# A change to a kernel

A Trainium2 kernel in raw Bass. Each change is traced through the code before it is run; then its result is given, and at the end why.

## The inputs

From the reference program:

~~~python
kernel_name = 'mk_gnn_resnorm_d1_gnn_r32_1f46d2'
_drawn_inputs = setup_inputs
def setup_inputs(seed: int=0):
    np.random.seed(seed)
    _w = jnp.asarray
    def _rec_inputs():
        import jax
        import jax.numpy as jnp
        _gk = jax.random.key(seed)
        x = -0.0003713 + 1 * jax.random.normal(jax.random.fold_in(_gk, 1), (50000, 128), jnp.float32)
        _s = jax.random.randint(jax.random.fold_in(_gk, 2), (25000,), 0, 50000, jnp.int32)
        _d = jax.random.randint(jax.random.fold_in(_gk, 3), (25000,), 0, 50000, jnp.int32)
        _loop = jnp.arange(50000, dtype=jnp.int32)
        src = jnp.concatenate([_s, _d, _loop])
        dst = jnp.concatenate([_d, _s, _loop])
        _o = jnp.argsort(dst, stable=True)
        src = src[_o]
        dst = dst[_o]
        return (x, src, dst)
    x, src, dst = _rec_inputs()
    def _L0_gnn_setup():
        import jax, jax.numpy as jnp
        import numpy as np
        NUM_NODES = 3125
        NUM_EDGES = 50000
        IN_DIM = 128
        OUT_DIM = 128
        key = jax.random.key(seed)
        k_x, k_e, k_ws, k_bs, k_wn, k_bn = jax.random.split(key, 6)
        bound = 1.0 / np.sqrt(IN_DIM)
        return {'x': jax.random.normal(k_x, (NUM_NODES, IN_DIM), dtype=jnp.float32), 'W_self': jax.random.uniform(k_ws, (OUT_DIM, IN_DIM), jnp.float32, -bound, bound), 'b_self': jax.random.uniform(k_bs, (OUT_DIM,), jnp.float32, -bound, bound), 'W_neigh': jax.random.uniform(k_wn, (OUT_DIM, IN_DIM), jnp.float32, -bound, bound), 'b_neigh': jax.random.uniform(k_bn, (OUT_DIM,), jnp.float32, -bound, bound), 'edge_index': jax.random.randint(k_e, (2, NUM_EDGES), 0, NUM_NODES, dtype=jnp.int64)}
    _L0_gnn_all = _L0_gnn_setup()
    _L0_gnn_in = {k: v for k, v in _L0_gnn_all.items() if k in ('W_self', 'b_self', 'W_neigh', 'b_neigh')}
    del _L0_gnn_all
    return {'x': x, 'src': src, 'dst': dst, 'L0_gnn_W_self': _L0_gnn_in['W_self'], 'L0_gnn_b_self': _L0_gnn_in['b_self'], 'L0_gnn_W_neigh': _L0_gnn_in['W_neigh'], 'L0_gnn_b_neigh': _L0_gnn_in['b_neigh']}
def setup_inputs(seed=0):
    import zlib
    import numpy as np
    out = dict(_drawn_inputs(seed))
    spreads = {}
    factors = {}
    for name, (base, spread) in spreads.items():
        noise = np.random.default_rng([zlib.crc32(name.encode()), seed]).standard_normal(out[name].shape)
        drawn = base * np.exp(spread * noise) if base else spread * noise
        out[name] = jnp.asarray(drawn.astype(out[name].dtype))
    for name, factor in factors.items():
        out[name] = (out[name] * factor).astype(out[name].dtype)
    return out
~~~

## The kernel

This version passes the check below. Parts that the changes do not touch are left out, as marked.

~~~python
import numpy as np
import concourse.bass as bass
from concourse import mybir
from contextlib import ExitStack
FP32 = mybir.dt.float32
BF16 = mybir.dt.bfloat16
INT32 = mybir.dt.int32
ALU = mybir.AluOpType
ACT = mybir.ActivationFunctionType
AXIS_X = mybir.AxisListType.X
P = 128
NODES, DIM, EDGES = 50000, 128, 100000
EPS = 1e-5
EDGE_ROWS = 125
EDGE_COLS = EDGES // EDGE_ROWS
BLOCK = 200
BLOCKS = EDGES // BLOCK
BLOCKS_PER_ROW = EDGE_COLS // BLOCK
# ... lines 19 to 22 left out
COLUMNS = 4
SPREAD = 99
ENTRIES = SPREAD * COLUMNS
WINDOW = 312
SHIFT_BITS = 8
# ... lines 28 to 33 stand in the diff
DEEP = 4
# ... lines 35 to 38 left out
PICK_AT = (0, 192, 472)
PICK = 800
LONGEST = WINDOW - P
LAP = 4096
# ... lines 43 to 48 left out
RING = 84
GATHER_SEMS = 8
SUM_BANKS = 3
LOAD = 4
GEN_EDGES = 125
# ... lines 54 to 60 left out
        def sb(name, shape, dtype=FP32):
            return ctx.enter_context(nc.sbuf_tensor(name, shape, dtype))
        def sem(name):
            return ctx.enter_context(nc.semaphore(name))
# ... lines 65 to 81 left out
def build_constants(nc, sb, sem, w_self, b_self, w_neigh, b_neigh):
    k = Constants()
# ... lines 84 to 90 stand in the diff
    k.wn = sb("wn", [P, DIM])
    k.wsum = sb("wsum", [P, DIM])
# ... lines 93 to 96 left out
    k.bs_row = sb("bs_row", [1, DIM])
    k.bn_row = sb("bn_row", [1, DIM])
    k.bias_row = sb("bias_row", [1, 2, DIM])
    k.bias_rest = sb("bias_rest", [1, 2, 2, DIM])
    k.bias_part = sb("bias_part", [1, 3, 2, DIM], BF16)
    k.bias = sb("bias", [BIAS_ROWS, TRIO, DIM], BF16)
    k.row0 = sb("row0", [P, P])
    k.is_row0 = sb("is_row0", [P, 1])
# ... lines 105 to 108 left out
def return_sems(k, sem):
    k.iotas = sem("iotas")
    k.weights_landed = sem("weights_landed")
    k.bn_landed = sem("bn_landed")
    k.consts_made = sem("consts_made")
    k.weights_turned = sem("weights_turned")
    k.weights_copied = sem("weights_copied")
    k.parts_made = sem("parts_made")
    k.parts_landed = sem("parts_landed")
def build_common_case(nc, ctx, k, x, src, dst, out):
    def sb(name, shape, dtype=FP32):
        return ctx.enter_context(nc.sbuf_tensor(name, shape, dtype))
    def sem(name):
        return ctx.enter_context(nc.semaphore(name))
# ... lines 123 to 160 stand in the diff
    chunk_dst = sb("chunk_dst", [P, ENTRIES])
    first_node = sb("first_node", [P, ENTRIES])
    local = sb("local", [P, ENTRIES])
# ... lines 164 to 170 stand in the diff
    expected = sb("expected", [1, TRIOS])
# ... lines 172 to 186 left out
    minus_mean = [sb(f"minus_mean{i}", [P, TRIO]) for i in range(DEEP)]
# ... lines 188 to 211 stand in the diff
    firsts_spread = sem("firsts_spread")
# ... lines 213 to 250 left out
    cleared_at = {lap_read_by(lap): lap for lap in range(LAPS - 1)}
# ... lines 252 to 270 stand in the diff
                sp.dma_start(x_in[tau % DEEP][0:tiles_of(tau)[1], 0:tiles_of(tau)[0], :], rows_of(x, tau)).then_inc(x_landed[tau % DEEP], 16)
# ... lines 272 to 277 left out
            def store_degrees(part, j0, j1):
                sp.wait_ge(degrees_done, part)
                for j in range(j0, j1):
                    sp.dma_start(degrees_dram[j * SPREAD * PARTS:(j + 1) * SPREAD * PARTS, :].rearrange("(p a) n -> p a n", a=PARTS),
                                 degrees[:, j, :].unsqueeze(1).to_broadcast([SPREAD, PARTS, P])).then_inc(degrees_stored, 16)
                sp.wait_ge(degrees_stored, 16 * j1)
            def store(tau):
                tiles, rows = tiles_of(tau)
                sp.wait_ge(result_done, tau + 1)
# ... lines 287 to 300 stand in the diff
                sp.dma_start(k.bias[TRIO * PARTS:BIAS_ROWS, q, :], k.bias_part[:, :, 1, :]).then_inc(k.parts_landed, 16)
# ... lines 302 to 314 left out
            for i in range(DEEP):
# ... lines 316 to 361 stand in the diff
                    pool.wait_ge(gathered[tau % GATHER_SEMS], gathers_upto(tau - GATHER_SEMS))
                if c >= RING:
                    pool.wait_ge(triples_summed, (c - RING) // TRIO + 2)
                nc.gpsimd.indirect_dma_start(ring[:, c % RING, :], None, x,
                                             bass.IndirectOffsetOnAxis(ap=chunk_src[:, c:c + 1], axis=0)
# ... lines 367 to 377 left out
        def _(dve):
            chain = [0]
            def link(ins):
                chain[0] += 1
# ... lines 382 to 509 stand in the diff
                dve.wait_ge(firsts_spread, part)
                link(v.tensor_copy(first_node[:, c0:c1], list_bank[:, 0:c1 - c0]))
                v.tensor_copy(offset_all[:, t0:t1], first_node[0:1, c0:c1:TRIO])
                v.tensor_tensor(carry[:, carry0:carry1], chunk_dst[:, carry0 * TRIO + TRIO - 1:carry1 * TRIO:TRIO],
                                first_node[:, (carry0 + 1) * TRIO:carry1 * TRIO + 1:TRIO], ALU.is_equal)
                link(v.tensor_tensor(local[:, c0:c1].rearrange("p (t q) -> p t q", q=TRIO),
                                     chunk_dst[:, c0:c1].rearrange("p (t q) -> p t q", q=TRIO),
                                     first_node[:, c0:c1:TRIO].unsqueeze(2).to_broadcast([P, t1 - t0, TRIO]), ALU.subtract))
# ... lines 518 to 527 stand in the diff
                dve.wait_ge(fields_turned, part)
                v.tensor_copy(chunk_src[:, c0:c1], list_bank[:, 0:c1 - c0]).then_inc(chunks_known, 1)
                v.tensor_copy(chunk_dst[:, c0:c1], list_bank[:, c1 - c0:2 * (c1 - c0)]).then_inc(chunks_known, 1)
# ... lines 531 to 536 stand in the diff
                firsts = first_node[0:1, 0:TRIOS * TRIO + 1]
                starts = firsts[:, 0:TRIOS * TRIO:TRIO]
                link(v.tensor_tensor(gap[:], firsts[:, 1:CHUNKS + 1], firsts[:, 0:CHUNKS], ALU.subtract))
                count(0, gap[:], LONGEST, ALU.is_gt)
                link(v.tensor_tensor(gap[:, 0:TRIOS - 1], firsts[:, 1:(TRIOS - 1) * TRIO:TRIO], starts[:, 0:TRIOS - 1], ALU.subtract))
                count(1, gap[:, 0:TRIOS - 1], SPANS[1][0], ALU.is_lt)
# ... lines 543 to 556 left out
                v.reduce_sum(checks[0:SPREAD, 3:4], kept_in_tile[:], AXIS_X).then_inc(checks_done, 1)
# ... lines 558 to 563 left out
            def build_picks(tau):
                if tau >= DEEP:
                    dve.wait_ge(triples_summed, tau - DEEP + 1)
                for c in chunks_of(tau):
                    q = c % TRIO
                    lo, hi = SPANS[q]
                    ins = v.tensor_scalar(pick[tau % DEEP][:, PICK_AT[q]:PICK_AT[q] + hi - lo], columns[:, lo:hi],
                                          local[:, c:c + 1], None, ALU.is_equal)
                ins.then_inc(pick_built, 1)
            def residual(tau):
# ... lines 574 to 578 left out
                v.scalar_tensor_tensor(y[tau % DEEP][0:rows, 0:tiles, :],
                                       h_bank[b][0:rows, 0:tiles * DIM].rearrange("p (q d) -> p q d", q=tiles), 0.0,
                                       x_in[tau % DEEP][0:rows, 0:tiles, :], ALU.max, ALU.add).then_inc(y_done, 1)
# ... lines 582 to 588 left out
            def statistics(tau):
# ... lines 590 to 592 left out
                for q in range(tiles):
                    ins = v.bn_stats(stats[b][0:rows, q, :], y[b][0:rows, q, :])
                ins.then_inc(stats_done, 1)
            def aggregate(tau):
# ... lines 597 to 599 left out
                for q in range(tiles):
                    ins = v.bn_aggr(mean_var[b][0:rows, q, :], stats[b][0:rows, q, :])
                ins.then_inc(mean_var_done, 1)
# ... lines 603 to 607 left out
            def scale_mean(tau):
# ... lines 609 to 611 left out
                v.scalar_tensor_tensor(minus_mean[b][0:rows, 0:tiles], mean_var[b][0:rows, 0:tiles, 0], -1.0,
                                       rstd[b][0:rows, 0:tiles], ALU.mult, ALU.mult).then_inc(norm_ready, 1)
            def later_lists(t):
# ... lines 615 to 629 left out
                    degrees_end(1, 2)
# ... lines 631 to 639 stand in the diff
                    degrees_start(2, COLUMNS)
# ... lines 641 to 654 stand in the diff
# ... lines 655 to 658 left out
            degrees_bits(0, 1, range(6, SHIFT_BITS))
# ... lines 660 to 681 left out
# ... lines 682 to 691 stand in the diff
            def turn_x(tau):
# ... lines 693 to 697 left out
                for q in range(tiles):
                    ins = nc.tensor.transpose(xt_bank[b][:, q * P:q * P + rows], x_in[tau % DEEP][0:rows, q, :], k.identity[0:rows, 0:rows])
                ins.then_inc(xt_turned, 1)
            def sum_chunks(tau):
# ... lines 702 to 709 left out
                for c in chunks:
                    q = c % TRIO
                    lo, hi = SPANS[q]
                    ins = mm(sums[:, lo:hi], ring[:, c % RING, :], pick[tau % DEEP][:, PICK_AT[q]:PICK_AT[q] + hi - lo],
                             start=(tau == 0 and q == 0), stop=(c == chunks[-1]), skip_group_check=True)
                ins.then_inc(triples_summed, 1)
            def products(tau):
# ... lines 717 to 726 left out
                for q in range(tiles):
                    h = h_bank[b][0:rows, q * DIM:q * DIM + DIM]
                    at = (tau * TRIO + q) * P % LAP
                    mm(h, x_t[b][:, q, 0:rows], k.wsum_t[:], start=False, stop=False)
                    ins = mm(h, sums_t[:, at:at + rows], k.wn_t[:], start=False, stop=(q == tiles - 1))
                ins.then_inc(h_done, 1)
            def turn_lists(part, j0, j1):
                pe.wait_ge(fields_done, part)
                for a in range(2):
                    for j in range(j0, j1):
                        at = (a * (j1 - j0) + j - j0) * SPREAD
                        ins = nc.tensor.transpose(list_bank[:, at:at + SPREAD], pair_value[:, a, j, :], k.identity[0:SPREAD, 0:SPREAD])
                ins.then_inc(fields_turned, 1)
            def spread_firsts(part, j0, j1):
                pe.wait_ge(chunks_known, 2 * part)
                mm(list_bank[:, 0:(j1 - j0) * SPREAD], k.row0[:], chunk_dst[:, j0 * SPREAD:j1 * SPREAD],
                   start=True, stop=True).then_inc(firsts_spread, 1)
            def later_lists(t):
                if t == 11:
                    turn_lists(2, 1, 2)
                if t == 13:
                    spread_firsts(2, 1, 2)
                if t == 39:
# ... lines 750 to 759 stand in the diff
# ... lines 760 to 767 left out
            mm(list_bank[0:1, 0:4], k.ones[:, 0:1], checks[:], start=True, stop=True).then_inc(checks_summed, 1)
        @block_.scalar
        def _(act):
            for i, w_t in enumerate((k.ws_t, k.wn_t, k.wsum_t)):
                act.wait_ge(k.weights_turned, i + 1)
                nc.scalar.copy(w_t[:], bank[3 + i][:, 0:P]).then_inc(k.weights_copied, 1)
# ... lines 774 to 780 left out
            def place_sums(tau):
                if tau % LOAD == 0:
                    load_offsets(tau)
                at = act.snap(held[tau % LOAD], min_val=0, max_val=LAP - 1)
# ... lines 785 to 797 left out
                nc.scalar.copy(sums_t[:, bass.ds(at, SPAN)], sum_bank[tau % SUM_BANKS][:, 0:SPAN]).then_inc(sums_placed, 1)
# ... lines 799 to 813 left out
            def normalise(tau):
# ... lines 815 to 819 left out
                for q in range(tiles):
                    ins = nc.scalar.activation(result[b][0:rows, q, :], y[b][0:rows, q, :], ACT.Identity,
                                               bias=minus_mean[b][0:rows, q:q + 1], scale=rstd[b][0:rows, q:q + 1])
                ins.then_inc(result_done, 1)
# ... lines 824 to 835 left out
def build_general_case(nc, ctx, k, x, src, dst, out):
    ROW = DIM + 4
    def sb(name, shape, dtype=FP32):
        return ctx.enter_context(nc.sbuf_tensor(name, shape, dtype))
    def sem(name):
        return ctx.enter_context(nc.semaphore(name))
# ... lines 842 to 905 left out
    with nc.Block() as block:
        @block.sync
        def _(sp):
            def program(sp):
                sp.dma_start(bs[:], k.inputs[1].rearrange("(a d) -> a d", a=1).partition_broadcast(P)).then_inc(bs_landed, 16)
# ... lines 911 to 914 left out
                with sp.Fori(0, GEN_STEPS, 1) as s:
                    edges = bass.ds(s * GEN_EDGES, GEN_EDGES)
                    sp.dma_start(dst_line[:], dst[edges].rearrange("(a e) -> a e", a=1).partition_broadcast(GEN_EDGES)).then_inc(step_landed, 16)
                    sp.dma_start(dst_own[:], dst[edges].rearrange("(e a) -> e a", a=1)).then_inc(step_landed, 16)
                    sp.dma_start(src_own[:], src[edges].rearrange("(e a) -> e a", a=1)).then_inc(step_landed, 16)
# ... lines 920 to 955 left out
                    def link(ins):
                        links[0] += 1
                        ins.then_inc(order, 1)
                        dve.wait_ge(order, s * EDGE_LINKS + links[0])
# ... lines 960 to 978 left out
                    def link(ins):
                        links[0] += 1
                        ins.then_inc(order, 1)
                        dve.wait_ge(order, n * TILE_LINKS + (GEN_STEPS * EDGE_LINKS + links[0]))
# ... lines 983 to 995 left out
        def _(pe):
            def program(pe):
                mm = nc.tensor.matmul
# ... lines 999 to 1038 left out
~~~

## The check

Each version is built for the chip and then run in the instruction-level simulator with its race detector on. The run must end, and the outputs must be finite and agree with the reference within bounds. A version can fail by a data race, a semaphore race, a deadlock, NaN or inf, wrong values, a read of memory that it has not written, or a refusal by the build. The simulator fills memory that was never written with NaN and refuses most reads of bytes that still belong to an earlier tile. The race detector takes semaphore waits and drains, with what follows from them, as order. Queue order serves between TensorE's matmuls and transposes, except in the row-tile case below; on another engine it does not order a compute instruction's write after an earlier compute instruction's read, whatever the distance. It also counts as data races, when nothing orders them, two engines on one PSUM bank and 32-partition quadrant, reads included; two matmuls from different row tiles of one tiling mode into one bank and quadrant; and two Pool instructions in which different Q7 cores both read or both write the same 16 partitions, the cores being counted from each operand's start partition. A wait on an engine's compute instruction covers its earlier compute instructions. Most reads of SBUF or PSUM bytes last written under another tensor's name are refused, padding included.

## Change 1, to the kernel above

~~~diff
--- before.py
+++ after.py
@@ -28,6 +28,7 @@
 HIGH_BITS = -(1 << 16)
 PAD = 400
 NO_NODE = 65535
+AT_ONCE = 2
 TRIO = 3
 TRIOS = -(-TILES // TRIO)
 FIRST_TRIOS = SPREAD // TRIO
@@ -84,7 +85,6 @@
     k.column = sb("column", [P, P])
     k.partition = sb("partition", [P, 1])
     k.identity = sb("identity", [P, P])
-    k.before = sb("before", [P, P])
     k.ones = sb("ones", [P, 1])
     k.eps = sb("eps", [P, 1])
     k.ws = sb("ws", [P, DIM])
@@ -123,38 +123,39 @@
     def scratch(name, shape, dtype):
         return nc.dram_tensor(name, shape, dtype, kind="Internal").ap()
     w_self, b_self, w_neigh, b_neigh = k.inputs
-    words_padded = scratch("words_padded", (EDGES + PAD, 1), INT32)
-    kept_upto_dram = scratch("kept_upto_dram", (BLOCKS, BLOCK), FP32)
-    ends_dram = scratch("ends_dram", (1, EDGE_ROWS * 2 * BLOCKS_PER_ROW), FP32)
+    src_padded = scratch("src_padded", (EDGES + PAD, 1), INT32)
+    dst_padded = scratch("dst_padded", (EDGES + PAD, 1), INT32)
     degrees_dram = scratch("degrees_dram", (ENTRIES * PARTS, P), BF16)
     edge_src = sb("edge_src", [EDGE_ROWS, EDGE_COLS], INT32)
     edge_dst = sb("edge_dst", [EDGE_ROWS, EDGE_COLS + 1], INT32)
     flag_a = sb("flag_a", [EDGE_ROWS, EDGE_COLS])
     flag_b = sb("flag_b", [EDGE_ROWS, EDGE_COLS])
-    kept_upto = sb("kept_upto", [EDGE_ROWS, EDGE_COLS])
-    dst_if_kept = sb("dst_if_kept", [EDGE_ROWS, EDGE_COLS], INT32)
-    edge_words = sb("edge_words", [EDGE_ROWS, EDGE_COLS], INT32)
-    pad_words = sb("pad_words", [1, PAD], INT32)
-    rows_before = sb("rows_before", [EDGE_ROWS, 1])
-    ends = sb("ends", [EDGE_ROWS, 2, BLOCKS_PER_ROW])
-    all_ends = sb("all_ends", [SPREAD, EDGE_ROWS, 2, BLOCKS_PER_ROW])
-    below = [sb(f"below{j}", [SPREAD, EDGE_ROWS * BLOCKS_PER_ROW]) for j in range(COLUMNS)]
+    pads = sb("pads", [1, 2, PAD], INT32)
+    end_dst = sb("end_dst", [1, BLOCKS], INT32)
+    end_at = sb("end_at", [1, BLOCKS])
+    ends = sb("ends", [1, 2, BLOCKS])
+    ones_row = sb("ones_row", [1, P])
+    below = [sb(f"below{j}", [SPREAD, BLOCKS]) for j in range(COLUMNS)]
+    dst_ahead = sb("dst_ahead", [SPREAD, COLUMNS, BLOCK])
+    rank_bound = sb("rank_bound", [SPREAD, COLUMNS])
     limit = sb("limit", [SPREAD, COLUMNS])
     counts = sb("counts", [SPREAD, 2, COLUMNS])
     block = sb("block", [SPREAD, 2, COLUMNS])
     block_index = sb("block_index", [SPREAD, 2, COLUMNS], INT32)
     in_block = sb("in_block", [SPREAD, 2, COLUMNS])
-    kept_block = sb("kept_block", [SPREAD, COLUMNS, BLOCK])
-    dst_block = sb("dst_block", [SPREAD, COLUMNS, BLOCK], INT32)
+    dst_block = sb("dst_block", [SPREAD, 2, COLUMNS, BLOCK], INT32)
     place = sb("place", [SPREAD, 2, COLUMNS])
     place_index = sb("place_index", [SPREAD, 2, COLUMNS], INT32)
     checks = sb("checks", [P, 4])
     check_sums = sb("check_sums", [1, 4])
     check_all = sb("check_all", [1, 1])
-    window = [sb(f"window{i}", [SPREAD, COLUMNS, WINDOW], INT32) for i in range(2)]
-    low = sb("low", [SPREAD, COLUMNS, WINDOW], INT32)
-    moves = sb("moves", [SPREAD, COLUMNS, WINDOW], INT32)
-    first_low = sb("first_low", [SPREAD, COLUMNS])
+    src_window = sb("src_window", [SPREAD, COLUMNS, WINDOW], INT32)
+    dst_window = sb("dst_window", [SPREAD, COLUMNS, WINDOW + 1], INT32)
+    tile_dst = sb("tile_dst", [SPREAD, COLUMNS, WINDOW + 1], INT32)
+    words = [sb(f"words{i}", [SPREAD, AT_ONCE, WINDOW], INT32) for i in range(2)]
+    flag = sb("flag", [SPREAD, AT_ONCE, WINDOW])
+    moves = sb("moves", [SPREAD, AT_ONCE, WINDOW], INT32)
+    first_dst = sb("first_dst", [SPREAD, COLUMNS])
     pair_field = sb("pair_field", [SPREAD, 2, COLUMNS, P], INT32)
     pair_value = sb("pair_value", [SPREAD, 2, COLUMNS, P])
     chunk_src = sb("chunk_src", [P, ENTRIES], INT32)
@@ -164,7 +165,6 @@
     carry = sb("carry", [P, TRIOS])
     offset_all = sb("offset_all", [1, ENTRIES // TRIO], INT32)
     offsets = sb("offsets", [1, ENTRIES // TRIO + LOAD], INT32)
-    tile_window = [sb(f"tile_window{i}", [SPREAD, COLUMNS, WINDOW], INT32) for i in range(2)]
     raw_at = sb("raw_at", [SPREAD, WINDOW])
     kept_in_tile = sb("kept_in_tile", [SPREAD, COLUMNS])
     degrees = sb("degrees", [SPREAD, COLUMNS, P], BF16)
@@ -188,24 +188,20 @@
     result = [sb(f"result{i}", [P, TRIO, DIM]) for i in range(DEEP)]
     bank = [ctx.enter_context(nc.psum_tensor(f"bank{i}", [P, 512], FP32)) for i in range(8)]
     sum_bank, xt_bank, h_bank, list_bank = bank[0:3], bank[3:5], bank[5:7], bank[7]
+    ends_bank = bank[0:2]
     edges_landed = sem("edges_landed")
     next_landed = sem("next_landed")
     next_set = sem("next_set")
     pads_set = sem("pads_set")
     padded_stored = sem("padded_stored")
-    row_counts = sem("row_counts")
-    rows_summed = sem("rows_summed")
-    upto_done = sem("upto_done")
-    upto_stored = sem("upto_stored")
-    ends_done = sem("ends_done")
-    ends_stored = sem("ends_stored")
     ends_landed = sem("ends_landed")
+    ends_known = sem("ends_known")
+    ends_spread = sem("ends_spread")
     blocks_found = sem("blocks_found")
     block_landed = [sem(f"block_landed{i}") for i in range(2 * COLUMNS)]
     places_found = sem("places_found")
     window_landed = [sem(f"window_landed{i}") for i in range(COLUMNS)]
     tile_window_landed = [sem(f"tile_window_landed{i}") for i in range(COLUMNS)]
-    words_done = sem("words_done")
     fields_done = sem("fields_done")
     fields_turned = sem("fields_turned")
     chunks_known = sem("chunks_known")
@@ -252,19 +248,19 @@
     with nc.Block() as block_:
         @block_.sync
         def _(sp):
-            sp.dma_start(edge_src[:], src.rearrange("(p e) -> p e", p=EDGE_ROWS)).then_inc(edges_landed, 16)
-            sp.dma_start(edge_dst[:, 0:EDGE_COLS], dst.rearrange("(p e) -> p e", p=EDGE_ROWS)).then_inc(edges_landed, 16)
-            sp.wait_ge(next_set, 1)
-            sp.dma_start(edge_dst[0:EDGE_ROWS - 1, EDGE_COLS:EDGE_COLS + 1],
-                         dst.rearrange("(p e) -> p e", p=EDGE_ROWS)[1:EDGE_ROWS, 0:1],
-                         allow_slow_non_contiguous=True).then_inc(next_landed, 16)
+            sp.dma_start(end_dst[:], dst.rearrange("(b e) -> b e", e=BLOCK)[:, BLOCK - 1:BLOCK].rearrange("b o -> o b"),
+                         allow_slow_non_contiguous=True).then_inc(ends_landed, 16)
+            for padded, edges in ((dst_padded, dst), (src_padded, src)):
+                sp.dma_start(padded[0:EDGES, :].rearrange("(p e) o -> p (e o)", p=EDGE_ROWS),
+                             edges.rearrange("(p e) -> p e", p=EDGE_ROWS)).then_inc(padded_stored, 16)
+            sp.wait_ge(pads_set, 2)
+            for a, padded in enumerate((src_padded, dst_padded)):
+                sp.dma_start(padded[EDGES:EDGES + PAD, :].rearrange("e o -> o e"), pads[:, a, :]).then_inc(padded_stored, 16)
             sp.dma_start(k.ws[:], w_self).then_inc(k.weights_landed, 16)
             sp.dma_start(k.wn[:], w_neigh).then_inc(k.weights_landed, 16)
             sp.dma_start(k.bs_row[:], b_self.rearrange("(a d) -> a d", a=1)).then_inc(k.weights_landed, 16)
             sp.dma_start(k.bn_row[:], b_neigh.rearrange("(a d) -> a d", a=1)).then_inc(k.weights_landed, 16)
             sp.dma_start(k.bn[:], b_neigh.rearrange("(a d) -> a d", a=1).partition_broadcast(P)).then_inc(k.bn_landed, 16)
-            sp.wait_ge(pads_set, 1)
-            sp.dma_start(words_padded[EDGES:EDGES + PAD, :].rearrange("e o -> o e"), pad_words[:]).then_inc(padded_stored, 16)
             def load_x(tau):
                 if tau >= DEEP:
                     sp.wait_ge(y_done, tau - DEEP + 1)
@@ -287,14 +283,12 @@
                 sp.dma_start(rows_of(out, tau), result[tau % DEEP][0:rows, 0:tiles, :]).then_inc(stored[tau % DEEP], 16)
             for tau in range(DEEP):
                 load_x(tau)
-            sp.wait_ge(ends_done, 1)
-            sp.dma_start(ends_dram[0, :].rearrange("(p w) -> p w", p=EDGE_ROWS), ends[:].rearrange("p a b -> p (a b)")).then_inc(ends_stored, 16)
-            sp.wait_ge(upto_done, 1)
-            sp.dma_start(kept_upto_dram.rearrange("(p b) e -> p (b e)", p=EDGE_ROWS), kept_upto[:]).then_inc(upto_stored, 16)
-            sp.wait_ge(ends_stored, 16)
-            sp.dma_start(all_ends[:].rearrange("p a b c -> p (a b c)"), ends_dram.partition_broadcast(SPREAD)).then_inc(ends_landed, 16)
-            sp.wait_ge(words_done, 1)
-            sp.dma_start(words_padded[0:EDGES, :].rearrange("(p e) o -> p (e o)", p=EDGE_ROWS), edge_words[:]).then_inc(padded_stored, 16)
+            sp.dma_start(edge_src[:], src.rearrange("(p e) -> p e", p=EDGE_ROWS)).then_inc(edges_landed, 16)
+            sp.dma_start(edge_dst[:, 0:EDGE_COLS], dst.rearrange("(p e) -> p e", p=EDGE_ROWS)).then_inc(edges_landed, 16)
+            sp.wait_ge(next_set, 1)
+            sp.dma_start(edge_dst[0:EDGE_ROWS - 1, EDGE_COLS:EDGE_COLS + 1],
+                         dst.rearrange("(p e) -> p e", p=EDGE_ROWS)[1:EDGE_ROWS, 0:1],
+                         allow_slow_non_contiguous=True).then_inc(next_landed, 16)
             sp.wait_ge(k.parts_made, 3)
             for q in range(TRIO):
                 sp.dma_start(k.bias[q * PARTS:(q + 1) * PARTS, q, :], k.bias_part[:, :, 0, :]).then_inc(k.parts_landed, 16)
@@ -316,46 +310,46 @@
                 sp.wait_ge(stored[i], 16 * len(range(i, TRIOS, DEEP)))
         @block_.gpsimd
         def _(pool):
-            def iota(out_, pattern, multiplier):
-                return nc.gpsimd.iota(out_, pattern, base=0, channel_multiplier=multiplier, allow_small_or_imprecise_dtypes=True)
+            def iota(out_, pattern, multiplier, base=0):
+                return nc.gpsimd.iota(out_, pattern, base=base, channel_multiplier=multiplier, allow_small_or_imprecise_dtypes=True)
+            iota(end_at[:], [[BLOCK, BLOCKS]], 0, BLOCK - 1).then_inc(k.iotas, 1)
+            iota(limit[:], [[P * SPREAD, COLUMNS]], P).then_inc(k.iotas, 1)
             iota(k.column[:], [[1, P]], 0).then_inc(k.iotas, 1)
             iota(k.partition[:], [[1, 1]], 1).then_inc(k.iotas, 1)
-            iota(limit[:], [[P * SPREAD, COLUMNS]], P).then_inc(k.iotas, 1)
+            iota(raw_at[:], [[1, WINDOW]], 0).then_inc(k.iotas, 1)
             iota(columns[:], [[1, SPAN]], 0).then_inc(k.iotas, 1)
-            iota(raw_at[:], [[1, WINDOW]], 0).then_inc(k.iotas, 1)
             iota(expected[:], [[TRIO * P, TRIOS]], 0).then_inc(k.iotas, 1)
             nc.gpsimd.memset(sums_t[:, 0:MARGIN], 0.0).then_inc(sums_cleared, 1)
             nc.gpsimd.memset(sums_t[:, LAP:LAP + MARGIN], 0.0).then_inc(sums_cleared, 1)
-            pool.wait_ge(upto_stored, 16)
-            def load_kept_blocks(js):
+            def load_blocks(a, js):
                 for j in js:
-                    nc.gpsimd.indirect_dma_start(kept_block[:, j, :], None, kept_upto_dram,
-                                                 bass.IndirectOffsetOnAxis(ap=block_index[:, 0, j:j + 1], axis=0)
-                                                 ).then_inc(block_landed[j], 16)
+                    nc.gpsimd.indirect_dma_start(dst_block[:, a, j, :], None, dst.rearrange("(b e) -> b e", e=BLOCK),
+                                                 bass.IndirectOffsetOnAxis(ap=block_index[:, a, j:j + 1], axis=0)
+                                                 ).then_inc(block_landed[a * COLUMNS + j], 16)
             def load_windows(js):
                 for j in js:
-                    nc.gpsimd.indirect_dma_start(window[0][:, j, :], None, words_padded,
-                                                 bass.IndirectOffsetOnAxis(ap=place_index[:, 0, j:j + 1], axis=0)
-                                                 ).then_inc(window_landed[j], 16)
+                    for mine, padded in ((dst_window, dst_padded), (src_window, src_padded)):
+                        nc.gpsimd.indirect_dma_start(mine[:, j, :], None, padded,
+                                                     bass.IndirectOffsetOnAxis(ap=place_index[:, 0, j:j + 1], axis=0)
+                                                     ).then_inc(window_landed[j], 16)
+            def load_tile_windows(js):
+                for j in js:
+                    nc.gpsimd.indirect_dma_start(tile_dst[:, j, :], None, dst_padded,
+                                                 bass.IndirectOffsetOnAxis(ap=place_index[:, 1, j:j + 1], axis=0)
+                                                 ).then_inc(tile_window_landed[j], 16)
             pool.wait_ge(blocks_found, 1)
-            load_kept_blocks([0])
-            pool.wait_ge(blocks_found, 2)
-            load_kept_blocks(range(1, COLUMNS))
-            pool.wait_ge(padded_stored, 32)
+            load_blocks(0, [0])
+            pool.wait_ge(padded_stored, 64)
             pool.wait_ge(places_found, 1)
             load_windows([0])
+            pool.wait_ge(blocks_found, 2)
+            load_blocks(0, range(1, COLUMNS))
             pool.wait_ge(blocks_found, 3)
-            for j in range(COLUMNS):
-                nc.gpsimd.indirect_dma_start(dst_block[:, j, :], None, dst.rearrange("(b e) -> b e", e=BLOCK),
-                                             bass.IndirectOffsetOnAxis(ap=block_index[:, 1, j:j + 1], axis=0)
-                                             ).then_inc(block_landed[COLUMNS + j], 16)
+            load_blocks(1, range(COLUMNS))
             pool.wait_ge(places_found, 2)
+            load_tile_windows(range(COLUMNS))
+            pool.wait_ge(places_found, 3)
             load_windows(range(1, COLUMNS))
-            pool.wait_ge(places_found, 3)
-            for j in range(COLUMNS):
-                nc.gpsimd.indirect_dma_start(tile_window[0][:, j, :], None, words_padded,
-                                             bass.IndirectOffsetOnAxis(ap=place_index[:, 1, j:j + 1], axis=0)
-                                             ).then_inc(tile_window_landed[j], 16)
             def gather(c):
                 tau = c // TRIO
                 if c % TRIO == 0 and tau >= GATHER_SEMS:
@@ -382,128 +376,116 @@
                 ins.then_inc(dve_order, 1)
                 dve.wait_ge(dve_order, chain[0])
             v = nc.vector
+            v.memset(pads[:, 0, :], 0).then_inc(pads_set, 1)
+            v.memset(pads[:, 1, :], NODES).then_inc(pads_set, 1)
             v.memset(edge_dst[:, EDGE_COLS:EDGE_COLS + 1], NO_NODE).then_inc(next_set, 1)
-            v.memset(pad_words[:], NODES + 1).then_inc(pads_set, 1)
+            v.memset(ones_row[:], 1.0)
+            dve.wait_ge(k.iotas, 4)
+            v.tensor_scalar(k.identity[:], k.column[:], k.partition[:, 0:1], None, ALU.is_equal).then_inc(k.consts_made, 1)
+            link(v.tensor_scalar(k.is_row0[:], k.partition[:], 0.0, None, ALU.is_equal))
+            v.tensor_scalar(k.row0[:], k.column[:], 0.0, k.is_row0[:, 0:1], ALU.mult, ALU.add)
+            dve.wait_ge(ends_landed, 16)
+            v.tensor_tensor(ends[:, 0, :], end_at[:], end_dst[:], ALU.subtract).then_inc(ends_known, 1)
+            v.tensor_copy(ends[:, 1, :], end_dst[:]).then_inc(ends_known, 1)
             v.memset(k.ones[:], 1.0)
             v.memset(k.eps[:], EPS)
             v.memset(checks[:], 0.0)
             for i in range(DEEP):
                 v.memset(degrees_t[i][:], 1.0)
             link(v.memset(k.bias[:], 0.0))
-            dve.wait_ge(k.iotas, 2)
-            v.tensor_scalar(k.before[:], k.column[:], k.partition[:, 0:1], None, ALU.is_gt)
-            v.tensor_scalar(k.identity[:], k.column[:], k.partition[:, 0:1], None, ALU.is_equal).then_inc(k.consts_made, 1)
-            link(v.tensor_scalar(k.is_row0[:], k.partition[:], 0.0, None, ALU.is_equal))
-            link(v.tensor_scalar(k.row0[:], k.column[:], 0.0, k.is_row0[:, 0:1], ALU.mult, ALU.add))
-            dve.wait_ge(edges_landed, 32)
-            v.tensor_tensor(flag_a[:], edge_src[:], edge_dst[:, 0:EDGE_COLS], ALU.not_equal)
-            dve.wait_ge(next_landed, 16)
-            link(v.tensor_tensor(flag_b[:], edge_dst[:, 1:EDGE_COLS + 1], edge_dst[:, 0:EDGE_COLS], ALU.is_equal))
-            link(v.tensor_tensor(flag_b[:], flag_a[:], flag_b[:], ALU.max))
-            v.tensor_tensor_scan(kept_upto[:], flag_b[:], flag_b[:], 0.0, ALU.add, ALU.max).then_inc(row_counts, 1)
-            dve.wait_ge(rows_summed, 1)
-            link(v.tensor_copy(rows_before[:], list_bank[0:EDGE_ROWS, 0:1]))
-            link(v.tensor_copy(checks[0:EDGE_ROWS, 2:3], kept_upto[:, EDGE_COLS - 1:EDGE_COLS]))
-            v.tensor_scalar(kept_upto[:], kept_upto[:], rows_before[:, 0:1], None, ALU.add).then_inc(upto_done, 1)
-            dve.wait_ge(upto_done, 1)
-            v.tensor_copy(ends[:, 0, :], kept_upto[:, BLOCK - 1:EDGE_COLS:BLOCK])
-            v.tensor_copy(ends[:, 1, :], edge_dst[:, BLOCK - 1:EDGE_COLS:BLOCK]).then_inc(ends_done, 1)
-            link(v.scalar_tensor_tensor(dst_if_kept[:], edge_dst[:, 0:EDGE_COLS], 1.0, flag_b[:], ALU.add, ALU.mult))
-            v.scalar_tensor_tensor(edge_words[:], edge_src[:], 16, dst_if_kept[:], ALU.logical_shift_left, ALU.bitwise_or).then_inc(words_done, 1)
-            dve.wait_ge(k.weights_landed, 64)
-            v.tensor_tensor(k.wsum[:], k.ws[:], k.wn[:], ALU.add).then_inc(k.consts_made, 1)
-            v.tensor_copy(k.bias_row[:, 0, :], k.bn_row[:])
-            link(v.tensor_tensor(k.bias_row[:, 1, :], k.bs_row[:], k.bn_row[:], ALU.add))
-            v.tensor_copy(k.bias_part[:, 0, :, :], k.bias_row[:]).then_inc(k.parts_made, 1)
-            dve.wait_ge(k.parts_made, 1)
-            link(v.tensor_tensor(k.bias_rest[:, 0, :, :], k.bias_row[:], k.bias_part[:, 0, :, :], ALU.subtract))
-            v.tensor_copy(k.bias_part[:, 1, :, :], k.bias_rest[:, 0, :, :]).then_inc(k.parts_made, 1)
-            dve.wait_ge(k.parts_made, 2)
-            link(v.tensor_tensor(k.bias_rest[:, 1, :, :], k.bias_rest[:, 0, :, :], k.bias_part[:, 1, :, :], ALU.subtract))
-            v.tensor_copy(k.bias_part[:, 2, :, :], k.bias_rest[:, 1, :, :]).then_inc(k.parts_made, 1)
-            link(v.tensor_tensor(flag_a[:], edge_dst[:, 1:EDGE_COLS + 1], edge_dst[:, 0:EDGE_COLS], ALU.is_lt))
-            v.reduce_sum(checks[0:EDGE_ROWS, 0:1], flag_a[:], AXIS_X)
-            dve.wait_ge(ends_landed, 16)
-            dve.wait_ge(k.iotas, 6)
             def find_blocks(a, j0, j1):
                 for j in range(j0, j1):
-                    ins = v.tensor_scalar(below[j][:].rearrange("p (a b) -> p a b", a=EDGE_ROWS), all_ends[:, :, a, :],
+                    ins = v.tensor_scalar(below[j][:], ends_bank[a][0:SPREAD, 0:BLOCKS],
                                           limit[:, j:j + 1], 0.0, (ALU.is_le, ALU.is_lt)[a], ALU.add, accum_out=counts[:, a, j:j + 1])
                 link(ins)
                 link(v.tensor_scalar(block[:, a, j0:j1], counts[:, a, j0:j1], float(BLOCKS - 1), None, ALU.min))
                 v.tensor_copy(block_index[:, a, j0:j1], block[:, a, j0:j1]).then_inc(blocks_found, 1)
-            def find_places(a, j0, j1):
+            def find_rank_places(j0, j1):
                 for j in range(j0, j1):
-                    dve.wait_ge(block_landed[a * COLUMNS + j], 16)
-                    ins = v.tensor_scalar(below[j][:, 0:BLOCK], (kept_block, dst_block)[a][:, j, :], limit[:, j:j + 1], 0.0,
-                                          (ALU.is_le, ALU.is_lt)[a], ALU.add, accum_out=in_block[:, a, j:j + 1])
+                    dve.wait_ge(block_landed[j], 16)
+                v.tensor_tensor(dst_ahead[:, j0:j1, :], dst_block[:, 0, j0:j1, :],
+                                raw_at[:, 0:BLOCK].unsqueeze(1).to_broadcast([SPREAD, j1 - j0, BLOCK]), ALU.subtract)
+                link(v.scalar_tensor_tensor(rank_bound[:, j0:j1], block[:, 0, j0:j1], float(BLOCK), limit[:, j0:j1], ALU.mult, ALU.subtract))
+                for j in range(j0, j1):
+                    ins = v.tensor_scalar(below[j][:, 0:BLOCK], dst_ahead[:, j, :], rank_bound[:, j:j + 1], 0.0,
+                                          ALU.is_ge, ALU.add, accum_out=in_block[:, 0, j:j + 1])
                 link(ins)
-                link(v.scalar_tensor_tensor(place[:, a, j0:j1], block[:, a, j0:j1], float(BLOCK), in_block[:, a, j0:j1], ALU.mult, ALU.add))
-                v.tensor_copy(place_index[:, a, j0:j1], place[:, a, j0:j1]).then_inc(places_found, 1)
+                link(v.scalar_tensor_tensor(place[:, 0, j0:j1], block[:, 0, j0:j1], float(BLOCK), in_block[:, 0, j0:j1], ALU.mult, ALU.add))
+                v.tensor_scalar(place_index[:, 0, j0:j1], place[:, 0, j0:j1], -1.0, None, ALU.add).then_inc(places_found, 1)
+            def find_tile_places(j0, j1):
+                for j in range(j0, j1):
+                    dve.wait_ge(block_landed[COLUMNS + j], 16)
+                    ins = v.tensor_scalar(below[j][:, 0:BLOCK], dst_block[:, 1, j, :], limit[:, j:j + 1], 0.0,
+                                          ALU.is_lt, ALU.add, accum_out=in_block[:, 1, j:j + 1])
+                link(ins)
+                link(v.scalar_tensor_tensor(place[:, 1, j0:j1], block[:, 1, j0:j1], float(BLOCK), in_block[:, 1, j0:j1], ALU.mult, ALU.add))
+                v.tensor_copy(place_index[:, 1, j0:j1], place[:, 1, j0:j1]).then_inc(places_found, 1)
+            dve.wait_ge(k.iotas, 7)
+            dve.wait_ge(ends_spread, 1)
             find_blocks(0, 0, 1)
             find_blocks(0, 1, COLUMNS)
-            find_places(0, 0, 1)
+            find_rank_places(0, 1)
+            dve.wait_ge(ends_spread, 2)
             find_blocks(1, 0, COLUMNS)
-            find_places(0, 1, COLUMNS)
             def pack_start(j0, j1):
-                js = slice(j0, j1)
+                js, at = slice(j0, j1), slice(0, j1 - j0)
                 for j in range(j0, j1):
-                    dve.wait_ge(window_landed[j], 16)
-                link(v.tensor_scalar(low[:, js, :], window[0][:, js, :], 0xFFFF, None, ALU.bitwise_and))
-                link(v.tensor_copy(first_low[:, js], low[:, js, 0]))
+                    dve.wait_ge(window_landed[j], 32)
+                v.tensor_tensor(flag[:, at, :], dst_window[:, js, 1:WINDOW + 1], dst_window[:, js, 0:WINDOW], ALU.is_equal)
+                link(v.tensor_copy(first_dst[:, js], dst_window[:, js, 0]))
                 for j in range(j0, j1):
-                    ins = v.tensor_scalar(moves[:, j, :], low[:, j, :], first_low[:, j:j + 1], 0.0, ALU.subtract, ALU.max)
+                    ins = v.scalar_tensor_tensor(moves[:, j - j0, :], dst_window[:, j, 0:WINDOW], first_dst[:, j:j + 1], flag[:, j - j0, :],
+                                                 ALU.subtract, ALU.mult)
                 link(ins)
-                link(v.scalar_tensor_tensor(window[1][:, js, :], window[0][:, js, :], HIGH_BITS, moves[:, js, :],
-                                            ALU.bitwise_and, ALU.bitwise_or))
-            def shift_select(two, js, bit):
+                link(v.scalar_tensor_tensor(words[1][:, at, :], src_window[:, js, :], 16, moves[:, at, :],
+                                            ALU.logical_shift_left, ALU.bitwise_or))
+            def shift_select(j0, j1, bit):
+                js = slice(0, j1 - j0)
                 step = 1 << bit
                 old, new = 1 - bit % 2, bit % 2
                 put = min(WINDOW, P + (1 << SHIFT_BITS) - 2 * step)
                 read = min(WINDOW, put + step)
-                link(v.tensor_scalar(moves[:, js, 0:read], two[old][:, js, 0:read], 31 - bit, 31,
+                link(v.tensor_scalar(moves[:, js, 0:read], words[old][:, js, 0:read], 31 - bit, 31,
                                      ALU.logical_shift_left, ALU.arith_shift_right))
-                link(v.scalar_tensor_tensor(two[new][:, js, 0:put], moves[:, js, 0:put], -1, two[old][:, js, 0:put],
+                link(v.scalar_tensor_tensor(words[new][:, js, 0:put], moves[:, js, 0:put], -1, words[old][:, js, 0:put],
                                             ALU.bitwise_xor, ALU.bitwise_and))
-            def shift_move(two, js, bit):
+            def shift_move(j0, j1, bit):
+                js = slice(0, j1 - j0)
                 step = 1 << bit
                 old, new = 1 - bit % 2, bit % 2
                 put = min(WINDOW, P + (1 << SHIFT_BITS) - 2 * step)
                 read = min(WINDOW, put + step)
-                link(v.copy_predicated(two[new][:, js, 0:read - step], moves[:, js, step:read], two[old][:, js, step:read]))
+                link(v.copy_predicated(words[new][:, js, 0:read - step], moves[:, js, step:read], words[old][:, js, step:read]))
             def pack_bits(j0, j1, bits):
                 for bit in bits:
-                    shift_select(window, slice(j0, j1), bit)
-                    shift_move(window, slice(j0, j1), bit)
+                    shift_select(j0, j1, bit)
+                    shift_move(j0, j1, bit)
             def pack_end(j0, j1):
-                js = slice(j0, j1)
-                final = window[1 - SHIFT_BITS % 2]
-                v.tensor_scalar(pair_field[:, 0, js, :], final[:, js, 0:P], 16, None, ALU.logical_shift_right)
-                link(v.tensor_scalar(pair_field[:, 1, js, :], final[:, js, 0:P], 0xFFFF, None, ALU.bitwise_and))
+                js, at = slice(j0, j1), slice(0, j1 - j0)
+                final = words[1 - SHIFT_BITS % 2]
+                v.tensor_scalar(pair_field[:, 0, js, :], final[:, at, 0:P], 16, None, ALU.logical_shift_right)
+                link(v.tensor_scalar(pair_field[:, 1, js, :], final[:, at, 0:P], 0xFFFF, None, ALU.bitwise_and))
                 for j in range(j0, j1):
-                    v.tensor_scalar(pair_value[:, 1, j, :], pair_field[:, 1, j, :], first_low[:, j:j + 1], -1.0, ALU.add, ALU.add)
+                    v.tensor_scalar(pair_value[:, 1, j, :], pair_field[:, 1, j, :], first_dst[:, j:j + 1], None, ALU.add)
                 v.tensor_copy(pair_value[:, 0, js, :], pair_field[:, 0, js, :]).then_inc(fields_done, 1)
             def degrees_start(j0, j1):
-                js = slice(j0, j1)
+                js, at = slice(j0, j1), slice(0, j1 - j0)
                 for j in range(j0, j1):
                     dve.wait_ge(tile_window_landed[j], 16)
-                v.tensor_scalar(low[:, js, :], tile_window[0][:, js, :], 0xFFFF, None, ALU.bitwise_and)
-                link(v.tensor_scalar(moves[:, js, :], tile_window[0][:, js, :], 16, None, ALU.logical_shift_right))
-                v.tensor_scalar(low[:, js, :], low[:, js, :], 0.0, None, ALU.is_equal)
+                v.tensor_tensor(flag[:, at, :], tile_dst[:, js, 1:WINDOW + 1], tile_dst[:, js, 0:WINDOW], ALU.not_equal)
                 for j in range(j0, j1):
-                    ins = v.scalar_tensor_tensor(tile_window[0][:, j, :], moves[:, j, :], limit[:, j:j + 1], raw_at[:], ALU.subtract, ALU.subtract)
+                    ins = v.scalar_tensor_tensor(moves[:, j - j0, :], tile_dst[:, j, 0:WINDOW], limit[:, j:j + 1], raw_at[:], ALU.subtract, ALU.subtract)
                 link(ins)
-                link(v.scalar_tensor_tensor(tile_window[1][:, js, :], tile_window[0][:, js, :], -1.0, low[:, js, :], ALU.mult, ALU.mult))
+                link(v.scalar_tensor_tensor(words[1][:, at, :], moves[:, at, :], -1.0, flag[:, at, :], ALU.mult, ALU.mult))
             def degrees_bits(j0, j1, bits):
-                for bit in bits:
-                    shift_select(tile_window, slice(j0, j1), bit)
-                    shift_move(tile_window, slice(j0, j1), bit)
+                pack_bits(j0, j1, bits)
             def degrees_end(j0, j1):
                 js = slice(j0, j1)
-                final = tile_window[1 - SHIFT_BITS % 2]
-                v.reduce_max(kept_in_tile[:, js], final[:, js, 0:P], AXIS_X)
-                v.tensor_copy(degrees[:, js, 0:1], final[:, js, 0:1])
-                link(v.tensor_tensor(degrees[:, js, 1:P], final[:, js, 1:P], final[:, js, 0:P - 1], ALU.subtract))
+                at = slice(0, j1 - j0)
+                final = words[1 - SHIFT_BITS % 2]
+                v.reduce_max(kept_in_tile[:, js], final[:, at, 0:P], AXIS_X)
+                v.tensor_copy(degrees[:, js, 0:1], final[:, at, 0:1])
+                link(v.tensor_tensor(degrees[:, js, 1:P], final[:, at, 1:P], final[:, at, 0:P - 1], ALU.subtract))
                 dve.sem_inc(degrees_done, 1)
             def spread_lists(part, t0, t1, carry0, carry1):
                 c0, c1 = t0 * TRIO, t1 * TRIO
@@ -518,10 +500,17 @@
                 link(v.scalar_tensor_tensor(local[:, carry0 * TRIO + TRIO - 1:carry1 * TRIO:TRIO], carry[:, carry0:carry1], float(LAP),
                                             local[:, carry0 * TRIO + TRIO - 1:carry1 * TRIO:TRIO], ALU.mult, ALU.add))
                 v.tensor_scalar(offsets[:, t0:t1], offset_all[:, t0:t1], LAP - 1, None, ALU.bitwise_and).then_inc(offsets_known, 1)
+            dve.wait_ge(k.weights_landed, 64)
+            v.tensor_tensor(k.wsum[:], k.ws[:], k.wn[:], ALU.add).then_inc(k.consts_made, 1)
+            v.tensor_copy(k.bias_row[:, 0, :], k.bn_row[:])
+            link(v.tensor_tensor(k.bias_row[:, 1, :], k.bs_row[:], k.bn_row[:], ALU.add))
+            v.tensor_copy(k.bias_part[:, 0, :, :], k.bias_row[:]).then_inc(k.parts_made, 1)
             pack_start(0, 1)
-            pack_bits(0, 1, range(0, 4))
-            find_places(1, 0, COLUMNS)
-            pack_bits(0, 1, range(4, SHIFT_BITS))
+            pack_bits(0, 1, range(0, 3))
+            find_tile_places(0, COLUMNS)
+            pack_bits(0, 1, range(3, 5))
+            find_rank_places(1, COLUMNS)
+            pack_bits(0, 1, range(5, SHIFT_BITS))
             pack_end(0, 1)
             def take_lists(part, j0, j1):
                 c0, c1 = j0 * SPREAD, j1 * SPREAD
@@ -531,6 +520,21 @@
                 dve.wait_ge(chunks_known, 2 * part)
             take_lists(1, 0, 1)
             spread_lists(1, 0, FIRST_TRIOS, 0, FIRST_TRIOS - 1)
+            dve.wait_ge(k.parts_made, 1)
+            link(v.tensor_tensor(k.bias_rest[:, 0, :, :], k.bias_row[:], k.bias_part[:, 0, :, :], ALU.subtract))
+            v.tensor_copy(k.bias_part[:, 1, :, :], k.bias_rest[:, 0, :, :]).then_inc(k.parts_made, 1)
+            dve.wait_ge(k.parts_made, 2)
+            link(v.tensor_tensor(k.bias_rest[:, 1, :, :], k.bias_rest[:, 0, :, :], k.bias_part[:, 1, :, :], ALU.subtract))
+            v.tensor_copy(k.bias_part[:, 2, :, :], k.bias_rest[:, 1, :, :]).then_inc(k.parts_made, 1)
+            def check_edges():
+                dve.wait_ge(edges_landed, 32)
+                dve.wait_ge(next_landed, 16)
+                v.tensor_tensor(flag_a[:], edge_src[:], edge_dst[:, 0:EDGE_COLS], ALU.is_equal)
+                link(v.tensor_tensor(flag_b[:], edge_dst[:, 1:EDGE_COLS + 1], edge_dst[:, 0:EDGE_COLS], ALU.not_equal))
+                link(v.tensor_tensor(flag_b[:], flag_a[:], flag_b[:], ALU.mult))
+                v.reduce_sum(checks[0:EDGE_ROWS, 2:3], flag_b[:], AXIS_X)
+                link(v.tensor_tensor(flag_a[:], edge_dst[:, 1:EDGE_COLS + 1], edge_dst[:, 0:EDGE_COLS], ALU.is_lt))
+                link(v.reduce_sum(checks[0:EDGE_ROWS, 0:1], flag_a[:], AXIS_X))
             def check():
                 def count(column, values, bound, how):
                     link(v.tensor_scalar(unused[:, 0:values.shape[1]], values, float(bound), 0.0, how, ALU.add, accum_out=faults[:, column:column + 1]))
@@ -631,9 +635,9 @@
                 if t == 20:
                     pack_start(2, COLUMNS)
                 if 21 <= t < 37 and t % 2:
-                    shift_select(window, slice(2, COLUMNS), (t - 21) // 2)
+                    shift_select(2, COLUMNS, (t - 21) // 2)
                 if 21 <= t < 37 and t % 2 == 0:
-                    shift_move(window, slice(2, COLUMNS), (t - 21) // 2)
+                    shift_move(2, COLUMNS, (t - 21) // 2)
                 if t == 37:
                     pack_end(2, COLUMNS)
                 if t == 38:
@@ -641,14 +645,16 @@
                 if t == 39:
                     take_lists(3, 2, COLUMNS)
                 if 39 <= t < 55 and t % 2:
-                    shift_select(tile_window, slice(2, COLUMNS), (t - 39) // 2)
+                    shift_select(2, COLUMNS, (t - 39) // 2)
                 if 39 <= t < 55 and t % 2 == 0:
-                    shift_move(tile_window, slice(2, COLUMNS), (t - 39) // 2)
+                    shift_move(2, COLUMNS, (t - 39) // 2)
                 if t == 41:
                     spread_lists(3, 2 * FIRST_TRIOS, ENTRIES // TRIO, 2 * FIRST_TRIOS - 1, TRIOS - 1)
                 if t == 55:
                     degrees_end(2, COLUMNS)
                 if t == 60:
+                    check_edges()
+                if t == 65:
                     check()
             build_picks(0)
             degrees_start(0, 1)
@@ -682,10 +688,9 @@
         @block_.tensor
         def _(pe):
             mm = nc.tensor.matmul
-            pe.wait_ge(k.consts_made, 1)
-            pe.wait_ge(row_counts, 1)
-            mm(list_bank[0:EDGE_ROWS, 0:1], k.before[0:EDGE_ROWS, 0:EDGE_ROWS], kept_upto[:, EDGE_COLS - 1:EDGE_COLS],
-               start=True, stop=True).then_inc(rows_summed, 1)
+            for a in range(2):
+                pe.wait_ge(ends_known, a + 1)
+                mm(ends_bank[a][0:SPREAD, 0:BLOCKS], ones_row[0:1, 0:SPREAD], ends[:, a, :], start=True, stop=True).then_inc(ends_spread, 1)
             pe.wait_ge(k.consts_made, 2)
             for i, w in enumerate((k.ws, k.wn, k.wsum)):
                 nc.tensor.transpose(bank[3 + i][:, 0:P], w[:], k.identity[:]).then_inc(k.weights_turned, 1)
@@ -750,10 +755,10 @@
                     turn_lists(3, 2, COLUMNS)
                 if t == 41:
                     spread_firsts(3, 2, COLUMNS)
+            turn_lists(1, 0, 1)
+            spread_firsts(1, 0, 1)
             pe.wait_ge(k.weights_copied, 3)
             pe.wait_ge(k.parts_landed, 16 * 2 * TRIO)
-            turn_lists(1, 0, 1)
-            spread_firsts(1, 0, 1)
             turn_x(0)
             summed = 0
             for t in range(TRIOS):
~~~

### Trace

1. Hunks in order.
 - Constants: `AT_ONCE = 2` added; `k.before` removed.
 - Buffers: `words_padded` becomes `src_padded` and `dst_padded`; the kept-count buffers go. New are `pads`, `end_dst`, `end_at`, `ones_row`, `dst_ahead`, `rank_bound`, `src_window`, `dst_window`, `tile_dst`, shared `words`/`flag`, and `first_dst`; `ends`, `moves` and `dst_block` change shape.
 - PSUM and semaphores: `ends_bank = bank[0:2]`, overlapping `sum_bank`; `ends_known` and `ends_spread` replace seven old names.
 - SP: block ends loaded first, DRAM-to-DRAM copies, pads, edges later.
 - Pool: new iota order, gathers for blocks, windows and tile windows.
 - DVE: new searches, packing and `check_edges`; bias parts later.
 - PE: two broadcasts at the start; the first `turn_lists` moves ahead of the bias wait.

2. Does the new rank formula name the same edge as before? `ends[:, 0, :] = end_at - end_dst`, that is i - dst[i]. Edges are sorted by dst and each node has one self-loop, last in its group by the stable sort. So dst[i] dropped edges precede i, and i - dst[i] is the number of kept edges before i. It never decreases. The last i with value <= r is the kept edge of rank r. Inside block b the test is dst - e >= 200b - r, which is `dst_ahead >= rank_bound`. Count minus one gives the place. For r = 0, edge 0 has value 0, so the place is never -1.

3. Last entries: ENTRIES = 396, so r reaches 50560, beyond 50000 kept edges. Counts clip at block 499, in_block is 200, place is 99999. `dst_window` reads 313 words, ending at 100312 < 100400. Edge 99999 has dst 49999 against pad 50000, so flag 0 and move 0. Pads have equal neighbours and move (50000 - 49999) = 1, so a pad lands in slot 0 and yields 49999 + 1 = 50000. Earlier the pad also meant node 50000 and source 0. Tile windows start at most at 100000 and end at 100313. Values and bounds agree.

4. Middle trip of packing: a kept edge with dst d must move left by the dropped edges since the start, d - first. `moves` holds (dst - first_dst) * flag; `words[1]` holds src<<16 | moves; bit 0 reads `words[1]`, bit 7 writes `words[1]`, and `pack_end` reads `words[1 - 0]`. Adding `first_dst` restores d with no -1, since the old code stored dst + 1. The degree half: dropped edges get raw_at - (dst - limit), kept edges 0, as the old low == 0 test gave. Right.

5. The shared `words`, `moves` and `flag`: can two packings overlap? Widths are 1, 1 and 2, within AT_ONCE. Part (2,4): start t=20, bits 21 to 36, `pack_end` 37, `degrees_start` 38, bits 39 to 54, end 55. Sequential. Part 0 runs before the loop and `degrees_start(0, 1)` follows `pack_end(0, 1)`. Much of the (1,2) schedule (615 to 629) is left out; the printed lines show no overlap.

6. Write-after-read on those buffers: `pack_end` reads `final` unlinked, then a linked instruction follows, whose wait covers it. `copy_predicated` is linked, so `moves` is free before the next write. In `pack_start` the unlinked `flag` is covered by the linked `first_dst` copy. In `degrees_start` the last product is linked and covers `flag`. `degrees_end` closes on a link too.

7. PE broadcasts: K=1, lhsT `ones_row[0:1, 0:99]`, rhs [1, 500] fp32, output [99, 500], 2000 bytes, within one 2 KiB bank. `ones_row` is set on DVE before `ends_known`; `end_dst` by `ends_landed` 16; `end_at` is the first iota of the four awaited. DVE reads bank 0 after `ends_spread` 1, while PE may write bank 1: different banks. Bank 1 is read after 2.

8. Does the leftover state of banks 0 and 1 spoil the sums? The Trainium skill's PSUM page says a write without `first_mm` adds where the bit is set. Trio 0 starts bank 0 explicitly. For trio 1 the printed start flag is False, and lines 702 to 709 are left out. But bank 1 is used again at trio 4 with its bits set by trio 1, so something must already clear it for each trio. The ring wait `(c - RING) // TRIO + 2` fits a carry matmul from the previous trio doing that. The later PE writes follow `fields_done`, which covers DVE's reads of `ends_bank`.

9. Semaphore counts. iotas: end_at, limit, column, partition make 4; raw_at, columns, expected make 7, awaited before limit and raw_at are used. `padded_stored`: two copies and two pads, 64. `window_landed[j]`: two DMAs, awaited at 32, the total. `blocks_found` in DVE order: rank 0, rank rest, tiles; Pool uses 1, 2, 3 alike. `places_found`: rank 0, tiles, rank rest; Pool uses 1 for `load_windows([0])`, 2 for tiles, 3 for the rest. Matches.

10. Deadlock? DVE reaches `find_tile_places` after `window_landed[0]`, which Pool issues after places 1; Pool then issues both block sets before waiting for places 2. SP waits `parts_made` 3, produced after `spread_lists(1)`, which needs `firsts_spread` from PE. PE now does `turn_lists(1)` and `spread_firsts(1)` before waiting `parts_landed`, so the cycle that the old order would have made is absent. PE's `consts_made` 2 comes from `wsum`, before `pack_start`. SP reaches weights after `pads_set` 2, set early on DVE.

11. New operands: `dst_ahead` takes int32 and a broadcast fp32, both from partition 0; `find_blocks` reads one PSUM tensor with an SBUF scalar. `row0` is now unlinked, but PE reads it after `chunks_known`. The bias memset is linked before SP's stores into it. `below[j]` is rewritten only after links.

12. `check_edges`: column 2 formerly summed kept edges, 50000; now it sums last self-loops, also 50000 = NODES = EDGES - NODES. `edge_dst` column 800 is set before `next_set`, and SP overwrites rows 0 to 123 after it. The flags are covered by links, and check moves to t=65, before the end of 131 trios. The comparison itself is left out, but the number is the same.

13. Space: about 48.9 KB goes and 43.1 KB comes, so nothing grows.

14. Weighing: no fault found on printed lines. The riskiest new access is `ends_bank` sharing banks with the sums; `dve.wait_ge(ends_spread, ...)` and the later `fields_done` wait close it. Remaining doubt lies in the left-out (1,2) schedule and the left-out users of removed names. The forecast is a pass.

Verdict before the run: it passes the check (chance of passing: 84 in 100).

### Result

The version passed the check.

## Why change 1 passed

A near version failed with a data race:

~~~text
RaceCondition: Single-core race (core 0)
READ(raw_at) without proper synchronization with prior op WRITE(raw_at) which is Pool instruction #10, but this READ is only synchronized with Pool instructions through #9.
Prior Instruction I-872 :  PL Iota out=[dt.float32@raw_at_set:[[312, 99], [1, 312]]] pattern=[[1, 312]] base=0 channel_multiplier=0  update:S[iotas]++1
Current Instruction I-2587 : DVE TensorTensor wait:S[block_landed0]>=16 out=[dt.float32@dst_ahead_set:[[800, 99], [1, 200]]] in=[dt.int32@dst_block_set:[[1600, 99], [1, 200]], dt.float32@raw_at_set:[[312, 99], [1, 200]]] op=AluOpType.subtract 
~~~

From that version to this one:

~~~diff
--- before.py
+++ after.py
@@ -421,4 +421,5 @@
                 link(v.scalar_tensor_tensor(place[:, 1, j0:j1], block[:, 1, j0:j1], float(BLOCK), in_block[:, 1, j0:j1], ALU.mult, ALU.add))
                 v.tensor_copy(place_index[:, 1, j0:j1], place[:, 1, j0:j1]).then_inc(places_found, 1)
+            dve.wait_ge(k.iotas, 7)
             dve.wait_ge(ends_spread, 1)
             find_blocks(0, 0, 1)
@@ -755,8 +756,8 @@
                 if t == 41:
                     spread_firsts(3, 2, COLUMNS)
+            turn_lists(1, 0, 1)
+            spread_firsts(1, 0, 1)
             pe.wait_ge(k.weights_copied, 3)
             pe.wait_ge(k.parts_landed, 16 * 2 * TRIO)
-            turn_lists(1, 0, 1)
-            spread_firsts(1, 0, 1)
             turn_x(0)
             summed = 0
~~~

The new rank search reads `raw_at`, which Pool fills fifth: `end_at`, `limit`, `column`, `partition`, `raw_at`. DVE's early `dve.wait_ge(k.iotas, 4)` covers only the first four.

The near version lacked `dve.wait_ge(k.iotas, 7)`. Its message names the pair: Pool Iota I-872 writing `raw_at`, and DVE I-2587 reading it for `dst_ahead`. The read was ordered through Pool instruction #9, while the iota is #10. Its wait on `block_landed0` covers the gather's data. That the gather was issued after the iota did not count as order. The added wait needs all seven printed iota increments, so `raw_at` is complete. This rule comes from the check and the message.

The other difference was not isolated by a run. DVE makes the last two bias parts after `spread_lists(1, ...)`, which needs PE's `fields_turned` and `firsts_spread`. SP issues the bias loads only after `sp.wait_ge(k.parts_made, 3)`. With PE waiting for `parts_landed` before `turn_lists(1, 0, 1)`, the three engines would wait in a circle, by the code. Issuing `turn_lists` and `spread_firsts` first breaks it. The near version's run stopped at the race, so that hang is not run.

On a chip. No chip run of this version is shown, and a pass in the simulator leaves that open.

The trace in hindsight. The forecast was right. Step 9 decided it, counting seven iotas "awaited before limit and raw_at are used". Step 10 closed the cycle over `parts_landed`.

Step 5 left the (1,2) schedule open, and step 8 guessed at a carry matmul behind the ring wait; both rest on left-out lines. The pass settles, for the simulator, that neither fails there, but not that the guessed matmul exists.

To carry over. When a change makes an early engine read a constant built by counted Pool instructions, count that constant's place in the new order against the wait value. When work is moved behind another engine's result, recheck that engine's earlier waits for a circle.
